# A change to a kernel

A Trainium2 kernel in raw Bass for eight cores. Each change is traced through the code before it is run; then its result is given, and at the end why.

## The inputs

From the reference program:

~~~python
kernel_name = 'mk_seq_postln_d1_jaxref_4096_8fc910'
def setup_inputs(seed: int = 0):
    np.random.seed(seed)
    _w = jnp.asarray
    def _L0_attn_setup():
        import jax, jax.numpy as jnp
        import numpy as np
        import math
        D_MODEL = 2048
        D_STATE = 16
        EXPAND = 2
        D_INNER = D_MODEL * EXPAND
        DT_RANK = math.ceil(D_MODEL / 16)
        BATCH, SEQ_LEN = (2, 512)
        key = jax.random.key(seed)
        ks = jax.random.split(key, 6)
        x = jax.random.normal(ks[0], (BATCH, SEQ_LEN, D_INNER), dtype=jnp.float32)
        A_log = jnp.log(jax.random.uniform(ks[1], (D_INNER, D_STATE), minval=0.5, maxval=16.0, dtype=jnp.float32))
        D = jnp.ones((D_INNER,), dtype=jnp.float32)
        x_proj_w = 0.02 * jax.random.normal(ks[2], (DT_RANK + 2 * D_STATE, D_INNER), dtype=jnp.float32)
        dt_init_std = DT_RANK ** (-0.5)
        dt_proj_w = jax.random.uniform(ks[3], (D_INNER, DT_RANK), minval=-dt_init_std, maxval=dt_init_std, dtype=jnp.float32)
        dt = jnp.exp(jax.random.uniform(ks[4], (D_INNER,), dtype=jnp.float32) * (math.log(0.1) - math.log(0.001)) + math.log(0.001))
        dt = jnp.clip(dt, 0.0001, None)
        dt_proj_b = dt + jnp.log(-jnp.expm1(-dt))
        return {'x': x, 'A_log': A_log, 'D': D, 'x_proj_w': x_proj_w, 'dt_proj_w': dt_proj_w, 'dt_proj_b': dt_proj_b}
    _L0_attn_in = _L0_attn_setup()
    def _L0_ffn_setup():
        import jax, jax.numpy as jnp
        import numpy as np
        QMAX = 127.0
        key = jax.random.key(seed)
        k1, k2 = jax.random.split(key)
        input_act = jax.random.normal(k1, (4, 2048, 4096), dtype=jnp.float32)
        weight = jax.random.normal(k2, (4096, 4096), dtype=jnp.float32) * 0.02
        return {'input_act': input_act, 'weight': weight}
    _L0_ffn_in = _L0_ffn_setup()
    _d = {
        "L0_attn_x": _L0_attn_in["x"],
        "L0_attn_A_log": _L0_attn_in["A_log"],
        "L0_attn_D": _L0_attn_in["D"],
        "L0_attn_x_proj_w": _L0_attn_in["x_proj_w"],
        "L0_attn_dt_proj_w": _L0_attn_in["dt_proj_w"],
        "L0_attn_dt_proj_b": _L0_attn_in["dt_proj_b"],
        "L0_ffn_weight": _L0_ffn_in["weight"],
    }
    _x0 = _d["L0_attn_x"]
    _d["L0_attn_x"] = jax.random.normal(jax.random.fold_in(jax.random.key(seed), 1), (4, 2048, 4096), dtype=_x0.dtype)
    del _x0
    return _d
~~~

## The kernel

This version passes the check below. Parts that the changes do not touch are left out, as marked.

~~~python
from contextlib import ExitStack
import numpy as np
import concourse.bass as bass
import concourse.mybir as mybir
from concourse.bass_utils import run_bass_kernel_spmd
F32 = mybir.dt.float32
BF16 = mybir.dt.bfloat16
F16 = mybir.dt.float16
AF = mybir.ActivationFunctionType
OP = mybir.AluOpType
AX = mybir.AxisListType
MAGIC = 1536.0
EPS = 1e-5
def _build(D, P, L, N, R):
    assert D == 4096 and P == 1024 and L == 1024 and N == 16 and R == 128
    T = P + L
    NT = D // 128
    G = NT * N
    NC8 = L // 128
    XP = R + 2 * N
    NB = D // 128
    NJ = D // 512
    nc = bass.Bass("TRN2", target_bir_lowering=False)
    def dram_in(name, shape, dt=F32):
        return nc.dram_tensor(name, shape, dt, kind="ExternalInput").ap()
    xT = dram_in("xT", [D, T])
    x_own = dram_in("x_own", [L, D])
    alog_in = dram_in("alog", [128, NT * N])
    dvec_in = dram_in("dvec", [128, NT])
    dtb_in = dram_in("dtb", [128, NT])
    xpw_in = dram_in("xpw", [128, NT * XP])
    dtw_in = dram_in("dtw", [R, D])
# ... lines 33 to 44 stand in the diff
            return es.enter_context(nc.semaphore(name))
        l_small, l_xw, l_dw = sem("l_small"), sem("l_xw"), sem("l_dw")
        l_x = [sem(f"l_x{k}") for k in range(4)]
        l_cst, l_C = sem("l_cst"), sem("l_C")
        l_xt = [sem(f"l_xt{k}") for k in range(2)]
        l_yst = [sem(f"l_yst{k}") for k in range(2)]
        l_xe = [sem(f"l_xe{k}") for k in range(2)]
# ... lines 52 to 66 stand in the diff
        v_z, v_nm, v_am, v_qs = sem("v_z"), sem("v_nm"), sem("v_am"), sem("v_qs")
        v_wam, v_wqs, v_ev = sem("v_wam"), sem("v_wqs"), sem("v_ev")
        v_tiny = sem("v_tiny")
        v_asc, v_fo, v_r = sem("v_asc"), sem("v_fo"), sem("v_r")
        v_var, v_n = sem("v_var"), sem("v_n")
        a_A, a_xc, a_dtin = sem("a_A"), sem("a_xc"), sem("a_dtin")
# ... lines 73 to 78 stand in the diff
        def sb(stack, name, cols, dt=F32, parts=128):
            return stack.enter_context(nc.sbuf_tensor(name, [parts, cols], dt))
        def pst(stack, name, cols, dt=F32):
# ... lines 82 to 87 stand in the diff
        damax = sb(es, "damax", NC8)
        dqs = sb(es, "dqs", NC8)
        dssq = sb(es, "dssq", NC8)
        dlnv = sb(es, "dlnv", NC8)
        drstd = sb(es, "drstd", NC8)
        asc = sb(es, "asc", NC8)
        wamax = sb(es, "wamax", NB)
        wrec = sb(es, "wrec", NB)
        wqs = sb(es, "wqs", NB)
        wsc = sb(es, "wsc", NB)
        rsum = sb(es, "rsum", NC8 * NJ)
        rssq = sb(es, "rssq", NC8 * NJ)
        fst = sb(es, "fst", NC8 * 8)
        esAD = ExitStack()
        dtin = sb(esAD, "dtin", T, BF16)
        dtw16 = sb(esAD, "dtw16", D, BF16)
# ... lines 104 to 110 left out
        dwf = sb(esX, "dwf", D)
        xld = [sb(esX, f"xld{k}", T) for k in range(4)]
        xb = [sb(esX, f"xb{k}", T, BF16) for k in range(4)]
        ps_dtin = pst(esX, "ps_dtin", T)
        ps_bc = pst(esX, "ps_bc", T)
# ... lines 116 to 121 left out
        Crep = sb(esD, "Crep", N * L, BF16)
# ... lines 123 to 129 left out
        x16 = [sb(esD, f"x16{k}", L, BF16) for k in range(2)]
        dD = [sb(esD, f"dD{k}", 128, BF16) for k in range(2)]
        Er = [sb(esD, f"Er{k}", P, BF16) for k in range(3)]
        dAr = [sb(esD, f"dAr{k}", L, BF16) for k in range(3)]
        hr = [sb(esD, f"hr{k}", L, BF16) for k in range(3)]
        gr = [sb(esD, f"gr{k}", L, BF16) for k in range(3)]
        carry = sb(esD, "carry", 2 * N)
        y16 = sb(esD, "y16", L, BF16)
        yT16 = [sb(esD, f"yT16{k}", L, BF16) for k in range(2)]
        ps_P = pst(esD, "ps_P", P)
        ps_O = pst(esD, "ps_O", L)
        ps_y = pst(esD, "ps_y", L)
        ps_dt = pst(esD, "ps_dt", 512)
        ps_tr = pst(esD, "ps_tr", 1024, BF16)
        esD.close()
        esAD.close()
        esF = ExitStack()
        xqT = sb(esF, "xqT", NT * L, BF16)
        slab = [sb(esF, f"slab{k}", NT * 512, BF16) for k in range(2)]
        Wn = [sb(esF, f"Wn{k}", D) for k in range(2)]
# ... lines 150 to 165 stand in the diff
                tr_at[("y", i - 1)] = len(tr_at)
            if i + 1 < NT:
# ... lines 168 to 177 stand in the diff
            sp.dma_start(out=xwf[:], in_=xpw_in[:]).then_inc(l_xw, 16)
            sp.dma_start(out=alog[:], in_=alog_in[:]).then_inc(l_small, 16)
            sp.dma_start(out=dtb[:], in_=dtb_in[:]).then_inc(l_small, 16)
# ... lines 181 to 186 stand in the diff
                    if i % 2 == 0:
                        sp.wait_ge(v_xc, (i - 4) // 2 + 1)
                    else:
                        sp.wait_ge(a_xc, (i - 4) // 2 + 1)
                sp.dma_start(out=xld[k][:], in_=xT[i * 128 : (i + 1) * 128, :]).then_inc(l_x[k], 16)
# ... lines 192 to 200 left out
            for q in range(4):
                sp.dma_start(
                    out=Crep[:, q * 4 * L : (q + 1) * 4 * L],
                    in_=bass.AP(c_hbm.tensor, q * 4 * L, [[0, 128], [1, 4 * L]]),
                ).then_inc(l_C, 16)
            for i in range(NT):
# ... lines 207 to 210 left out
                if i >= 1:
                    sp.wait_ge(a_tr, tr_at[("y", i - 1)] + 1)
                    sp.dma_start(
                        out=bass.AP(yT_hbm.tensor, (i - 1) * 128, [[D, 128], [128 * D, NC8], [1, 128]]),
# ... lines 215 to 218 left out
            sp.dma_start(
                out=bass.AP(yT_hbm.tensor, i * 128, [[D, 128], [128 * D, NC8], [1, 128]]),
# ... lines 221 to 225 left out
            def load_x(tt):
                if tt >= 2:
                    sp.wait_ge(l_dst[tt % 2], 16 * (tt // 2))
                    sp.wait_ge(a_q, tt - 1)
                sp.dma_start(out=xe[tt % 2], in_=x_own[tt * 128 : (tt + 1) * 128, :]).then_inc(l_xe[tt % 2], 16)
            def load_y(tt):
# ... lines 232 to 323 stand in the diff
        def _(pe):
            pe.wait_ge(v_xw, 1)
            for i in range(NT):
                if i % 2 == 0:
                    pe.wait_ge(v_xc, i // 2 + 1)
# ... lines 329 to 333 left out
                for c in range(T // 512):
                    mm = pe.matmul(ps_bc[0 : 2 * N, c * 512 : (c + 1) * 512],
                                   xw16[:, i * XP + R : (i + 1) * XP],
                                   xb[i % 4][:, c * 512 : (c + 1) * 512], start=(i == 0), stop=(i == NT - 1))
                mm.then_inc(p_xproj, 1)
            pe.wait_ge(v_bc, 1)
            for c in range(2 * NC8):
                mm = pe.matmul(ps_tr[:, c * 32 : (c + 1) * 32], bcS[:, c * 128 : (c + 1) * 128],
                               identb[0:32, 0:32], is_transpose=True, start=True, stop=True)
            mm.then_inc(p_bt, 1)
# ... lines 344 to 352 left out
            def transpose_u(i, half):
# ... lines 354 to 359 left out
                for c in range(NC8):
                    mm = pe.matmul(ps_tr[:, c * 128 : (c + 1) * 128],
                                   ubuf[:, half * P + c * 128 : half * P + (c + 1) * 128], identb[:],
                                   is_transpose=True, start=True, stop=True)
                mm.then_inc(p_tr, 1)
            def transpose_y(i):
                pe.wait_ge(a_tr, tr_at[("y", i)])
                pe.wait_ge(a_y, i + 1)
                for c in range(NC8):
                    mm = pe.matmul(ps_tr[:, c * 128 : (c + 1) * 128], y16[:, c * 128 : (c + 1) * 128],
                                   identb[:], is_transpose=True, start=True, stop=True)
                mm.then_inc(p_tr, 1)
            def dbx_prefix(g):
# ... lines 373 to 379 left out
                for c in range(NC8):
                    o = (n * NC8 + c) * 128
                    mm = pe.matmul(ps_P[:, c * 128 : (c + 1) * 128], uT[i % 2][:, c * 128 : (c + 1) * 128],
                                   diagP[:, o : o + 128], start=True, stop=True)
                mm.then_inc(p_P, 1)
            def dbx_own(g):
# ... lines 386 to 395 left out
                for c in range(NC8):
                    o = (n * NC8 + c) * 128
                    mm = pe.matmul(ps_O[:, c * 128 : (c + 1) * 128],
                                   uT[i % 2][:, P + c * 128 : P + (c + 1) * 128],
                                   diagO[:, o : o + 128], start=True, stop=True)
                mm.then_inc(p_O, 1)
            def sum_states(g):
# ... lines 403 to 412 left out
                for c in range(L // 512):
                    mm = pe.matmul(ps_y[:, c * 512 : (c + 1) * 512], identb[:],
                                   gr[g % 3][:, c * 512 : (c + 1) * 512], start=False, stop=(n == N - 1))
                mm.then_inc(p_ns, 1)
# ... lines 417 to 421 left out
            for g in range(G):
                i, n = divmod(g, N)
# ... lines 424 to 447 left out
            def transpose_q(tt, grp):
                k = kE(tt, grp)
                if grp == 0:
                    pe.wait_ge(a_q, tt + 1)
# ... lines 452 to 458 stand in the diff
                k = kW(b, grp)
                if grp == 0:
                    pe.wait_ge(a_wq, b + 1)
# ... lines 462 to 468 stand in the diff
                q = jg * NC8 + tt
                if jg == 0:
                    n = 16 + (2 * (tt - 3) if tt >= 4 else 0)
                    pe.wait_ge(v_ev, n)
                    pe.wait_ge(a_ev, n)
# ... lines 474 to 510 stand in the diff
                if i >= 4:
                    act.wait_ge(p_xproj, i - 3)
                act.activation(xb[i % 4][:], xld[i % 4][:], AF.Copy).then_inc(a_xc, 1)
            act.wait_ge(p_xproj, NT)
            act.activation(dtin[:, 0:1024], ps_dtin[:, 0:1024], AF.Copy).then_inc(a_dtin, 1)
            def exp_dt(i, c):
# ... lines 517 to 519 left out
                act.activation(ebuf[:, (c % 2) * 512 : (c % 2 + 1) * 512], ps_dt[:], AF.Exp,
                               bias=dtb[:, i : i + 1]).then_inc(a_exp, 1)
            def ln_dt(i, half):
                act.wait_ge(a_exp, 4 * i + 2 * half + 2)
                if half == 0:
                    act.activation(dts[i % 2][:, 0:P], ebuf[:], AF.Ln, bias=1.0,
                                   accum_out=tot[i % 2][:]).then_inc(a_ln, 1)
                else:
                    act.activation(dts[i % 2][:, P:T], ebuf[:], AF.Ln, bias=1.0).then_inc(a_ln, 1)
            def diag_D(i):
                if i >= 2:
                    act.wait_ge(p_ns, N * (i - 2) + 1)
                act.activation(dD[i % 2][:], identb[:], AF.Copy, scale=dvec[:, i : i + 1]).then_inc(a_dd, 1)
            def evac_u(i, half):
# ... lines 534 to 539 left out
                act.activation(uT[i % 2][:, half * P : (half + 1) * P], ps_tr[:], AF.Copy).then_inc(a_tr, 1)
            def evac_y(i):
# ... lines 542 to 544 left out
                act.activation(y16[:], ps_y[:], AF.Copy).then_inc(a_y, 1)
            def evac_yT(i):
# ... lines 547 to 549 left out
                act.activation(yT16[i % 2][:], ps_tr[:], AF.Copy).then_inc(a_tr, 1)
            def decay_prefix(g):
# ... lines 552 to 556 left out
                act.activation(Er[g % 3][:], dts[i % 2][:, 0:P], AF.Exp,
                               scale=A_sb[:, g : g + 1]).then_inc(a_E, 1)
            def decay_own(g):
# ... lines 560 to 564 left out
                act.activation(dAr[g % 3][:], dts[i % 2][:, P:T], AF.Exp,
                               scale=A_sb[:, g : g + 1]).then_inc(a_dA, 1)
# ... lines 567 to 581 left out
            for g in range(G):
                i, n = divmod(g, N)
# ... lines 584 to 601 left out
                        diag_D(i + 1)
                    if n == 13:
                        evac_u(i + 1, 1)
            evac_y(NT - 1)
# ... lines 606 to 614 stand in the diff
                               bias=eps_sb[:]).then_inc(a_rs, 1)
                act.wait_ge(a_rs, 2 * tt + 1)
# ... lines 617 to 628 stand in the diff
                dst = bass.AP(xqT, grp * 8 * L + tt * 128, [[NT * L, 128], [L, 8], [1, 128]])
                act.activation(dst, ps_T[k % 2][:].rearrange("p (a b) -> p a b", b=128), AF.Copy,
                               bias=-MAGIC).then_inc(a_ev, 1)
            def evac_W(b, grp):
                k = kW(b, grp)
                act.wait_ge(p_T, k + 1)
                if b >= 4 and b < 8:
                    act.wait_ge(l_dst[0], 16 * 4)
                    act.wait_ge(l_dst[1], 16 * 4)
# ... lines 638 to 648 stand in the diff
                quant_x(tt)
                quant_W(tt)
                evac_q(tt, 1)
# ... lines 652 to 684 stand in the diff
            def step(ins):
                ins.then_inc(v_tiny, 1)
                tiny[0] += 1
                v.wait_ge(v_tiny, tiny[0])
# ... lines 689 to 706 left out
            for n in range(N):
                for c in range(NC8):
                    o = (n * NC8 + c) * 128
                    ins = v.tensor_scalar_mul(diagP[:, o : o + 128], identb[:], BT[:, c * 32 + n : c * 32 + n + 1])
# ... lines 711 to 717 left out
            def reverse_sum(i):
                v.wait_ge(a_ln, 2 * i + 1)
                v.wait_ge(g_u, 2 * i + 1)
                nc.vector.tensor_tensor_scan(dts[i % 2][:, 0:P], ones[:], dts[i % 2][:, 0:P], tot[i % 2][:],
                                             OP.mult, OP.subtract).then_inc(v_R, 1)
            def last_state(g):
                v.wait_ge(a_E, g + 1)
                v.wait_ge(p_P, g + 1)
                nc.vector.scalar_tensor_tensor(Er[g % 3][:], Er[g % 3][:], 1.0, ps_P[:], OP.mult, OP.mult,
                                               accum_out=carry[:, g % 32 : g % 32 + 1]).then_inc(v_P, 1)
            def scan(g):
# ... lines 729 to 733 left out
                nc.vector.tensor_tensor_scan(hr[g % 3][:], dAr[g % 3][:], ps_O[:], carry[:, g % 32 : g % 32 + 1],
                                             OP.mult, OP.add).then_inc(v_O, 1)
# ... lines 736 to 745 left out
            def add_y(tt):
                v.wait_ge(l_xe[tt % 2], 16 * (tt // 2 + 1))
                v.wait_ge(l_ye, 16 * (tt + 1))
                nc.vector.scalar_tensor_tensor(xe[tt % 2], xe[tt % 2], 1.0, ye[:], OP.mult, OP.add,
                                               accum_out=zsum[:, tt : tt + 1]).then_inc(v_z, 1)
                v.wait_ge(v_z, tt + 1)
                v.tensor_scalar_mul(nmean[:, tt : tt + 1], zsum[:, tt : tt + 1], -1.0 / D).then_inc(v_nm, 1)
            def absmax_d(tt):
# ... lines 754 to 758 left out
                v.tensor_scalar_mul(dqs[:, tt : tt + 1], dqs[:, tt : tt + 1], 127.0).then_inc(v_qs, 1)
            def act_scale(tt):
                v.wait_ge(a_rs, 2 * tt + 2)
                nc.vector.scalar_tensor_tensor(asc[:, tt : tt + 1], damax[:, tt : tt + 1], 1.0 / 127.0,
                                               drstd[:, tt : tt + 1], OP.mult, OP.mult).then_inc(v_asc, 1)
            def absmax_W(b):
                v.wait_ge(l_W[b % 2], 16 * (b // 2 + 1))
                v.reduce_max(wamax[:, b : b + 1], Wn[b % 2][:], axis=AX.X,
                             apply_absolute_value=True).then_inc(v_wam, 1)
                v.wait_ge(v_wam, b + 1)
                step(v.reciprocal(wrec[:, b : b + 1], wamax[:, b : b + 1]))
                v.tensor_scalar_mul(wsc[:, b : b + 1], wamax[:, b : b + 1], 1.0 / 127.0)
                v.tensor_scalar_mul(wqs[:, b : b + 1], wrec[:, b : b + 1], 127.0).then_inc(v_wqs, 1)
            def evac_q(tt, grp):
                k = kE(tt, grp)
                v.wait_ge(p_T, k + 1)
                dst = bass.AP(xqT, grp * 8 * L + tt * 128, [[NT * L, 128], [L, 8], [1, 128]])
                v.tensor_scalar_add(dst, ps_T[k % 2][:].rearrange("p (a b) -> p a b", b=128),
                                    -MAGIC).then_inc(v_ev, 1)
            def evac_W(b, grp):
                k = kW(b, grp)
                v.wait_ge(p_T, k + 1)
                if b >= 4 and b < 8:
                    v.wait_ge(l_dst[0], 16 * 4)
                    v.wait_ge(l_dst[1], 16 * 4)
                dst = bass.AP(slab[(b // 4) % 2], grp * 8 * 512 + (b % 4) * 128, [[NT * 512, 128], [512, 8], [1, 128]])
                v.tensor_scalar_add(dst, ps_T[k % 2][:].rearrange("p (a b) -> p a b", b=128),
                                    -MAGIC).then_inc(v_ev, 1)
# ... lines 787 to 802 stand in the diff
                absmax_d(tt)
                if tt >= 1:
                    evac_q(tt - 1, 0)
                    evac_q(tt - 1, 2)
                    evac_W(tt - 1, 0)
                    evac_W(tt - 1, 2)
                    act_scale(tt - 1)
            for tt in range(4, 8):
# ... lines 811 to 813 left out
                if tt == 4:
                    evac_W(3, 0)
                    evac_W(3, 2)
                absmax_d(tt)
# ... lines 818 to 860 stand in the diff
            g_.wait_ge(l_dw, 16)
            g_.tensor_copy(dtw16[:], dwf[:]).then_inc(g_dw, 1)
            def make_u(i, half):
                g_.wait_ge(a_ln, 2 * i + half + 1)
                if half == 0:
                    g_.wait_ge(l_xt[i % 2], 16 * (i // 2 + 1))
                if i >= 1:
                    g_.wait_ge(p_tr, tr_at[("u", i - 1, half)] + 1)
                g_.tensor_tensor(ubuf[:, half * P : (half + 1) * P], dts[i % 2][:, half * P : (half + 1) * P],
                                 xt[i % 2][:, half * P : (half + 1) * P], OP.mult).then_inc(g_u, 1)
            def cast_x(i):
                if i >= 2:
                    g_.wait_ge(p_ns, N * (i - 2) + 1)
                g_.tensor_copy(x16[i % 2][:], xt[i % 2][:, P:T]).then_inc(g_x, 1)
# ... lines 875 to 877 left out
            g_.wait_ge(v_BT, 1)
            for n in range(8, N):
                for c in range(NC8):
                    o = (n * NC8 + c) * 128
                    k = (NC8 + c) * 32 + n
                    ins = g_.tensor_scalar(diagO[:, o : o + 128], identb[:], BT[:, k : k + 1], 1.0, OP.mult, OP.mult)
                ins.then_inc(g_dg, 1)
            g_.wait_ge(l_C, 64)
            for g in range(G):
                i, n = divmod(g, N)
                g_.wait_ge(v_O, g + 1)
                if g >= 3:
                    g_.wait_ge(p_ns, g - 2)
                g_.tensor_tensor(gr[g % 3][:], hr[g % 3][:], Crep[:, n * L : (n + 1) * L], OP.mult).then_inc(g_c, 1)
# ... lines 892 to 896 left out
                    if n == 10:
                        cast_x(i + 1)
            def centre(tt):
                g_.wait_ge(v_nm, tt + 1)
# ... lines 901 to 918 stand in the diff
           L0_attn_dt_proj_w, L0_attn_dt_proj_b, L0_ffn_weight):
    import ml_dtypes
    x = np.ascontiguousarray(np.asarray(L0_attn_x, dtype=np.float32))
    B, Tfull, Dm = x.shape
    A_log = np.asarray(L0_attn_A_log, np.float32)
    N = A_log.shape[1]
    R = np.asarray(L0_attn_dt_proj_w).shape[1]
    P = Tfull // 2
    L = Tfull // 2
    NT = Dm // 128
    key = (Dm, P, L, N, R)
    if key not in _NC_CACHE:
        _NC_CACHE[key] = _build(Dm, P, L, N, R)
    nc = _NC_CACHE[key]
    def by_tile(a):
        a = np.asarray(a, np.float32).reshape(NT, 128, -1)
        return np.ascontiguousarray(a.transpose(1, 0, 2).reshape(128, -1))
    alog = by_tile(A_log)
    dvec = by_tile(L0_attn_D)
    dtb = by_tile(L0_attn_dt_proj_b)
    xpw = by_tile(np.asarray(L0_attn_x_proj_w, np.float32).T)
    dtw = np.ascontiguousarray(np.asarray(L0_attn_dt_proj_w, np.float32).T)
# ... lines 941 to 946 stand in the diff
        xT = np.zeros((Dm, P + L), np.float32)
        if h == 1:
            xT[:, 0:P] = x[b, 0:P].T
        xT[:, P:] = x[b, h * L : (h + 1) * L].T
# ... lines 951 to 957 stand in the diff
    for c in range(8):
        b, h = c // 2, c % 2
        out[b, h * L : (h + 1) * L] = res.results[c]["out"]
    return out
~~~

## The check

Each version is built for the chip and then run in the instruction-level simulator with its race detector on. The run must end, and the outputs must be finite and agree with the reference within bounds. A version can fail by a data race, a semaphore race, a deadlock, NaN or inf, wrong values, a read of memory that it has not written, or a refusal by the build. The simulator fills memory that was never written with NaN and refuses most reads of bytes that still belong to an earlier tile. The race detector takes semaphore waits and drains, with what follows from them, as order. Queue order serves between TensorE's matmuls and transposes, except in the row-tile case below; on another engine it does not order a compute instruction's write after an earlier compute instruction's read, whatever the distance. It also counts as data races, when nothing orders them, two engines on one PSUM bank and 32-partition quadrant, reads included; two matmuls from different row tiles of one tiling mode into one bank and quadrant; and two Pool instructions in which different Q7 cores both read or both write the same 16 partitions, the cores being counted from each operand's start partition. A wait on an engine's compute instruction covers its earlier compute instructions. Most reads of SBUF or PSUM bytes last written under another tensor's name are refused, padding included.

## Change 1, to the kernel above

~~~diff
--- before.py
+++ after.py
@@ -33,12 +33,12 @@
     W_in = dram_in("W", [D, D])
     identb_in = dram_in("identb", [128, 128], BF16)
     identh_in = dram_in("identh", [128, 128], F16)
+    identf_in = dram_in("identf", [128, 128])
     out_hbm = nc.dram_tensor("out", [L, D], F32, kind="ExternalOutput").ap()
     c_hbm = nc.dram_tensor("c_st", [N, L], BF16).ap()
     yT_hbm = nc.dram_tensor("yT_st", [L, D], BF16).ap()
     d_hbm = nc.dram_tensor("d_st", [L, D], F32).ap()
     r_hbm = nc.dram_tensor("r_st", [L, D], F32).ap()
-    wsc_hbm = nc.dram_tensor("wsc_st", [D], F32).ap()
     es = ExitStack()
     with es:
         def sem(name):
@@ -52,15 +52,14 @@
         l_ye = sem("l_ye")
         l_dst = [sem(f"l_dst{k}") for k in range(2)]
         l_W = [sem(f"l_W{k}") for k in range(2)]
-        l_ws, l_wr = sem("l_ws"), [sem(f"l_wr{k}") for k in range(2)]
-        l_dch = [sem(f"l_dch{k}") for k in range(3)]
-        l_rst = [sem(f"l_rst{k}") for k in range(3)]
+        l_dch = [sem(f"l_dch{k}") for k in range(4)]
+        l_rst = [sem(f"l_rst{k}") for k in range(4)]
         l_rl = [sem(f"l_rl{k}") for k in range(4)]
         l_out = [sem(f"l_out{k}") for k in range(4)]
         p_xproj, p_bt = sem("p_xproj"), sem("p_bt")
         p_dtp, p_tr = sem("p_dtp"), sem("p_tr")
         p_P, p_O, p_ns = sem("p_P"), sem("p_O"), sem("p_ns")
-        p_T, p_F = sem("p_T"), sem("p_F")
+        p_T, p_F, p_w = sem("p_T"), sem("p_F"), sem("p_w")
         v_xw, v_xc, v_A, v_bc, v_dtin = sem("v_xw"), sem("v_xc"), sem("v_A"), sem("v_bc"), sem("v_dtin")
         v_BT, v_dg = sem("v_BT"), sem("v_dg")
         v_R, v_P, v_O = sem("v_R"), sem("v_P"), sem("v_O")
@@ -73,6 +72,7 @@
         a_exp, a_ln, a_dd = sem("a_exp"), sem("a_ln"), sem("a_dd")
         a_E, a_dA, a_y, a_tr = sem("a_E"), sem("a_dA"), sem("a_y"), sem("a_tr")
         a_ssq, a_rs, a_q = sem("a_ssq"), sem("a_rs"), sem("a_q")
+        a_wr = sem("a_wr")
         a_wq, a_ev, a_sq, a_fr = sem("a_wq"), sem("a_ev"), sem("a_sq"), sem("a_fr")
         g_dw, g_u, g_x, g_c = sem("g_dw"), sem("g_u"), sem("g_x"), sem("g_c")
         g_dg, g_d, g_eps = sem("g_dg"), sem("g_d"), sem("g_eps")
@@ -82,6 +82,7 @@
             return stack.enter_context(nc.psum_tensor(name, [128, cols], dt))
         identb = sb(es, "identb_sb", 128, BF16)
         identh = sb(es, "identh_sb", 128, F16)
+        identf = sb(es, "identf_sb", 128)
         eps_sb = sb(es, "eps_sb", 1)
         zsum = sb(es, "zsum", NC8)
         nmean = sb(es, "nmean", NC8)
@@ -150,16 +151,16 @@
         ye = sb(esF, "ye", D, BF16)
         qb = [sb(esF, f"qb{k}", D, F16) for k in range(2)]
         o16 = [sb(esF, f"o16{k}", 512, F16) for k in range(2)]
-        dch = [sb(esF, f"dch{k}", 512) for k in range(3)]
+        dch = [sb(esF, f"dch{k}", 512) for k in range(4)]
         wscR = [sb(esF, f"wscR{k}", 512) for k in range(2)]
         sqj = [sb(esF, f"sqj{k}", 512, BF16) for k in range(2)]
         ps_T = [pst(esF, f"ps_T{k}", 1024, F16) for k in range(2)]
-        ps_F = [pst(esF, f"ps_F{k}", 512) for k in range(6)]
+        ps_F = [pst(esF, f"ps_F{k}", 512) for k in range(5)]
+        ps_W = pst(esF, "ps_W", 512)
         esF.close()
         xe = [slab[1][:, k * 2 * D : (k + 1) * 2 * D].bitcast(F32) for k in range(2)]
-        wq16 = [Wn[k][:].bitcast(F16)[:, 0:D] for k in range(2)]
-        rl = [slab[0][:, k * 2 * D : (k + 1) * 2 * D].bitcast(F32) for k in range(2)]
-        rl += [Wn[k][:] for k in range(2)]
+        rl = [Wn[k][:] for k in range(2)]
+        rl += [slab[0][:, k * 2 * D : (k + 1) * 2 * D].bitcast(F32) for k in range(2)]
         tr_at = {("u", 0, 0): 0, ("u", 0, 1): 1}
         for i in range(NT):
             if i >= 1:
@@ -168,10 +169,14 @@
                 tr_at[("u", i + 1, 0)] = len(tr_at)
                 tr_at[("u", i + 1, 1)] = len(tr_at)
         tr_at[("y", NT - 1)] = len(tr_at)
+        def sE(tt):
+            return 2 * tt if tt < 4 else tt + 4
+        def sW(b):
+            return 2 * b + 1 if b < 4 else b + 8
         def kE(tt, grp):
-            return 8 * tt + grp if tt < 4 else 32 + 4 * (tt - 4) + grp
+            return 4 * sE(tt) + grp
         def kW(b, grp):
-            return 8 * b + 4 + grp if b < 4 else 48 + 4 * (b - 4) + grp
+            return 4 * sW(b) + grp
         blk = es.enter_context(nc.Block())
         @blk.sync
         def _(sp):
@@ -181,6 +186,7 @@
             sp.dma_start(out=dvec[:], in_=dvec_in[:]).then_inc(l_small, 16)
             sp.dma_start(out=identb[:], in_=identb_in[:]).then_inc(l_small, 16)
             sp.dma_start(out=identh[:], in_=identh_in[:]).then_inc(l_small, 16)
+            sp.dma_start(out=identf[:], in_=identf_in[:]).then_inc(l_small, 16)
             for i in range(NT):
                 k = i % 4
                 if i >= 4:
@@ -232,92 +238,31 @@
                 if tt >= 1:
                     sp.wait_ge(v_z, tt)
                 sp.dma_start(out=ye[:], in_=yT_hbm[tt * 128 : (tt + 1) * 128, :]).then_inc(l_ye, 16)
-            def load_W(b):
-                if b >= 2:
-                    sp.wait_ge(p_T, kW(b - 2, 3) + 1)
-                sp.dma_start(out=Wn[b % 2][:], in_=W_in[b * 128 : (b + 1) * 128, :]).then_inc(l_W[b % 2], 16)
-            def store_wsc(b):
-                sp.wait_ge(v_wqs, b + 1)
-                sp.dma_start(out=bass.AP(wsc_hbm.tensor, b * 128, [[1, 128], [1, 1]]),
-                             in_=wsc[:, b : b + 1]).then_inc(l_ws, 16)
-            def load_wscR(jg):
-                sp.wait_ge(l_ws, 16 * 4 * (jg + 1))
-                if jg >= 2:
-                    sp.wait_ge(v_fo, 8 * (jg - 1))
-                sp.dma_start(out=wscR[jg % 2][:],
-                             in_=bass.AP(wsc_hbm.tensor, jg * 512, [[0, 128], [1, 512]])).then_inc(l_wr[jg % 2], 16)
-            def load_dch(q):
-                jg, tt = divmod(q, NC8)
-                if q >= 3:
-                    sp.wait_ge(l_rst[q % 3], 16 * (q // 3))
-                    sp.wait_ge(a_sq, q - 2)
-                sp.wait_ge(l_dst[tt % 2], 16 * (tt // 2 + 1))
-                sp.dma_start(out=dch[q % 3][:],
-                             in_=bass.AP(d_hbm.tensor, tt * 128 * D + jg * 512, [[D, 128], [1, 512]])
-                             ).then_inc(l_dch[q % 3], 16)
+            def load_r(tt):
+                q = NC8 * (NJ - 2) + tt
+                sp.wait_ge(l_rst[q % 4], 16 * (q // 4 + 1))
+                if tt < 2:
+                    sp.wait_ge(a_wq, NB)
+                elif tt < 4:
+                    sp.wait_ge(p_F, NC8 * (NJ - 1))
+                else:
+                    sp.wait_ge(l_out[tt % 4], 16)
+                sp.dma_start(out=rl[tt % 4][:, 0 : D - 512],
+                             in_=r_hbm[tt * 128 : (tt + 1) * 128, 0 : D - 512]).then_inc(l_rl[tt % 4], 16)
             load_x(0)
             sp.wait_ge(l_yst[0], 16 * (NT // 2))
             sp.wait_ge(l_yst[1], 16 * (NT // 2))
             load_y(0)
-            load_W(0)
-            load_x(1)
-            load_W(1)
+            for b in range(2):
+                sp.dma_start(out=Wn[b][:], in_=W_in[b * 128 : (b + 1) * 128, :]).then_inc(l_W[b], 16)
+                if b == 0:
+                    load_x(1)
             load_y(1)
-            load_x(2)
-            load_y(2)
-            store_wsc(0)
-            load_W(2)
-            load_x(3)
-            load_y(3)
-            store_wsc(1)
-            load_W(3)
-            load_x(4)
-            load_y(4)
-            store_wsc(2)
-            store_wsc(3)
-            load_wscR(0)
-            load_dch(0)
-            load_x(5)
-            load_y(5)
-            load_dch(1)
-            load_x(6)
-            load_y(6)
-            load_dch(2)
-            load_x(7)
-            load_y(7)
-            load_W(4)
-            load_W(5)
-            for q in range(NC8 * NJ):
-                jg, tt = divmod(q, NC8)
-                if jg == 0:
-                    if tt == 4:
-                        store_wsc(4)
-                    if tt == 5:
-                        store_wsc(5)
-                        load_W(6)
-                    if tt == 6:
-                        store_wsc(6)
-                        load_W(7)
-                    if tt == 7:
-                        store_wsc(7)
-                        load_wscR(1)
-                        load_W(8)
-                        load_W(9)
-                if q + 3 < NC8 * NJ:
-                    load_dch(q + 3)
-                if jg >= 1 and jg + 1 < NJ and tt % 2 == 1:
-                    b = 4 * (jg + 1) + tt // 2
-                    store_wsc(b)
-                    if b + 2 < NB:
-                        load_W(b + 2)
-                    if tt == 7:
-                        load_wscR(jg + 1)
+            for tt in range(2, NC8):
+                load_x(tt)
+                load_y(tt)
             for tt in range(NC8):
-                q = NC8 * (NJ - 1) + tt
-                sp.wait_ge(l_rst[q % 3], 16 * (q // 3 + 1))
-                if tt >= 4:
-                    sp.wait_ge(l_out[tt % 4], 16)
-                sp.dma_start(out=rl[tt % 4], in_=r_hbm[tt * 128 : (tt + 1) * 128, :]).then_inc(l_rl[tt % 4], 16)
+                load_r(tt)
             for k in range(4):
                 sp.wait_ge(l_out[k], 32)
         @blk.tensor
@@ -452,7 +397,7 @@
                 free_T(k)
                 for c in range(8):
                     o = (grp * 8 + c) * 128
-                    mm = pe.matmul(ps_T[k % 2][:, c * 128 : (c + 1) * 128], qb[tt % 2][:, o : o + 128], identh[:],
+                    mm = pe.matmul(ps_T[k % 2][:, c * 128 : (c + 1) * 128], qb[sE(tt) % 2][:, o : o + 128], identh[:],
                                    is_transpose=True, start=True, stop=True)
                 mm.then_inc(p_T, 1)
             def transpose_W(b, grp):
@@ -462,7 +407,7 @@
                 free_T(k)
                 for c in range(8):
                     o = (grp * 8 + c) * 128
-                    mm = pe.matmul(ps_T[k % 2][:, c * 128 : (c + 1) * 128], wq16[b % 2][:, o : o + 128], identh[:],
+                    mm = pe.matmul(ps_T[k % 2][:, c * 128 : (c + 1) * 128], qb[sW(b) % 2][:, o : o + 128], identh[:],
                                    is_transpose=True, start=True, stop=True)
                 mm.then_inc(p_T, 1)
             def ffn(jg, tt):
@@ -474,37 +419,51 @@
                 elif tt == 0:
                     pe.wait_ge(v_ev, 24 + 8 * jg)
                     pe.wait_ge(a_ev, 24 + 8 * jg)
-                if q >= 6:
-                    pe.wait_ge(v_fo, q - 5)
+                if q >= 5:
+                    pe.wait_ge(v_fo, q - 4)
                 for kt in range(NT):
-                    mm = pe.matmul(ps_F[q % 6][:], xqT[:, kt * L + tt * 128 : kt * L + (tt + 1) * 128],
+                    mm = pe.matmul(ps_F[q % 5][:], xqT[:, kt * L + tt * 128 : kt * L + (tt + 1) * 128],
                                    slab[jg % 2][:, kt * 512 : (kt + 1) * 512], start=(kt == 0), stop=(kt == NT - 1))
                 mm.then_inc(p_F, 1)
+            def spread_scale(jg):
+                pe.wait_ge(v_wqs, 4 * jg + 4)
+                if jg >= 1:
+                    pe.wait_ge(a_wr, jg)
+                for c in range(4):
+                    b = 4 * jg + c
+                    mm = pe.matmul(ps_W[:, c * 128 : (c + 1) * 128], wsc[:, b : b + 1].to_broadcast([128, 128]),
+                                   identf[:], is_transpose=True, start=True, stop=True)
+                mm.then_inc(p_w, 1)
             for tt in range(4):
                 for grp in range(4):
                     transpose_q(tt, grp)
                 for grp in range(4):
                     transpose_W(tt, grp)
+            spread_scale(0)
             for tt in range(4):
                 ffn(0, tt)
                 for grp in range(4):
                     transpose_q(4 + tt, grp)
             for tt in range(4, 8):
-                ffn(0, tt)
                 for grp in range(4):
                     transpose_W(tt, grp)
+                if tt == 7:
+                    spread_scale(1)
+                ffn(0, tt)
             for jg in range(1, NJ):
                 for tt in range(NC8):
-                    ffn(jg, tt)
                     if jg + 1 < NJ:
                         b = 4 * (jg + 1) + tt // 2
                         transpose_W(b, 2 * (tt % 2))
                         transpose_W(b, 2 * (tt % 2) + 1)
+                        if tt == 7:
+                            spread_scale(jg + 1)
+                    ffn(jg, tt)
         @blk.scalar
         def _(act):
             act.add_instruction(mybir.InstLoadActFuncSet(
                 name=nc.get_next_instruction_name(), act_func_set_id=6))
-            act.wait_ge(l_small, 16 * 5)
+            act.wait_ge(l_small, 16 * 6)
             act.activation(alog[:], alog[:], AF.Exp).then_inc(a_A, 1)
             for i in range(1, NT, 2):
                 act.wait_ge(l_x[i % 4], 16 * (i // 4 + 1))
@@ -606,9 +565,9 @@
             evac_yT(NT - 1)
             def row_scale(tt):
                 act.wait_ge(g_d, tt + 1)
-                if tt >= 2:
-                    act.wait_ge(p_T, kE(tt - 2, 3) + 1)
-                act.activation(qb[tt % 2][:].bitcast(BF16), xe[tt % 2], AF.Square,
+                if sE(tt) >= 2:
+                    act.wait_ge(p_T, 4 * (sE(tt) - 1))
+                act.activation(qb[sE(tt) % 2][:].bitcast(BF16), xe[tt % 2], AF.Square,
                                accum_out=dssq[:, tt : tt + 1]).then_inc(a_ssq, 1)
                 act.wait_ge(a_ssq, tt + 1)
                 act.activation(dlnv[:, tt : tt + 1], dssq[:, tt : tt + 1], AF.Ln, scale=1.0 / D,
@@ -617,12 +576,18 @@
                 act.activation(drstd[:, tt : tt + 1], dlnv[:, tt : tt + 1], AF.Exp, scale=-0.5).then_inc(a_rs, 1)
             def quant_x(tt):
                 act.wait_ge(v_qs, tt + 1)
-                act.activation(qb[tt % 2][:], xe[tt % 2], AF.Copy, scale=dqs[:, tt : tt + 1],
+                act.activation(qb[sE(tt) % 2][:], xe[tt % 2], AF.Copy, scale=dqs[:, tt : tt + 1],
                                bias=MAGIC).then_inc(a_q, 1)
             def quant_W(b):
                 act.wait_ge(v_wqs, b + 1)
-                act.activation(wq16[b % 2], Wn[b % 2][:], AF.Copy, scale=wqs[:, b : b + 1],
+                if sW(b) >= 2:
+                    act.wait_ge(p_T, 4 * (sW(b) - 1))
+                act.activation(qb[sW(b) % 2][:], Wn[b % 2][:], AF.Copy, scale=wqs[:, b : b + 1],
                                bias=MAGIC).then_inc(a_wq, 1)
+                if b + 2 < NB:
+                    act.wait_ge(a_wq, b + 1)
+                    act.dma_start(out=Wn[b % 2][:],
+                                  in_=W_in[(b + 2) * 128 : (b + 3) * 128, :]).then_inc(l_W[b % 2], 16)
             def evac_q(tt, grp):
                 k = kE(tt, grp)
                 act.wait_ge(p_T, k + 1)
@@ -638,11 +603,27 @@
                 dst = bass.AP(slab[(b // 4) % 2], grp * 8 * 512 + (b % 4) * 128, [[NT * 512, 128], [512, 8], [1, 128]])
                 act.activation(dst, ps_T[k % 2][:].rearrange("p (a b) -> p a b", b=128), AF.Copy,
                                bias=-MAGIC).then_inc(a_ev, 1)
+            def scale_rows(jg):
+                act.wait_ge(p_w, jg + 1)
+                if jg >= 2:
+                    act.wait_ge(v_fo, NC8 * (jg - 1))
+                act.activation(wscR[jg % 2][:], ps_W[:], AF.Copy).then_inc(a_wr, 1)
             def square_r(q):
+                jg, tt = divmod(q, NC8)
                 act.wait_ge(v_r, q + 1)
                 if q >= 2:
                     act.wait_ge(a_sq, q - 1)
-                act.activation(sqj[q % 2][:], dch[q % 3][:], AF.Square, accum_out=rssq[:, q : q + 1]).then_inc(a_sq, 1)
+                src = rl[tt % 4][:, D - 512 : D] if jg == NJ - 1 else dch[q % 4][:]
+                act.activation(sqj[q % 2][:], src, AF.Square, accum_out=rssq[:, q : q + 1]).then_inc(a_sq, 1)
+            def final_scale(tt):
+                f = tt * 8
+                act.wait_ge(v_var, tt + 1)
+                act.activation(fst[:, f + 4 : f + 5], fst[:, f + 3 : f + 4], AF.Ln, bias=eps_sb[:]).then_inc(a_fr, 1)
+                act.wait_ge(a_fr, 2 * tt + 1)
+                act.activation(fst[:, f + 5 : f + 6], fst[:, f + 4 : f + 5], AF.Exp, scale=-0.5).then_inc(a_fr, 1)
+            def store_out(tt):
+                act.wait_ge(v_n, tt + 1)
+                act.dma_start(out=out_hbm[tt * 128 : (tt + 1) * 128, :], in_=rl[tt % 4]).then_inc(l_out[tt % 4], 16)
             act.wait_ge(g_eps, 1)
             for tt in range(4):
                 row_scale(tt)
@@ -652,33 +633,40 @@
                 evac_q(tt, 3)
                 evac_W(tt, 1)
                 evac_W(tt, 3)
+            scale_rows(0)
             for tt in range(4):
                 row_scale(4 + tt)
                 quant_x(4 + tt)
                 evac_q(4 + tt, 1)
                 evac_q(4 + tt, 3)
                 square_r(tt)
+            quant_W(4)
             for tt in range(4, 8):
-                quant_W(tt)
                 evac_W(tt, 1)
                 evac_W(tt, 3)
+                if tt == 7:
+                    scale_rows(1)
+                quant_W(tt + 1)
                 square_r(tt)
             for jg in range(1, NJ):
                 for tt in range(NC8):
+                    q = jg * NC8 + tt
                     if jg + 1 < NJ:
                         b = 4 * (jg + 1) + tt // 2
-                        if tt % 2 == 0:
-                            quant_W(b)
                         evac_W(b, 2 * (tt % 2) + 1)
-                    square_r(jg * NC8 + tt)
-            for tt in range(NC8):
-                f = tt * 8
-                act.wait_ge(v_var, tt + 1)
-                act.activation(fst[:, f + 4 : f + 5], fst[:, f + 3 : f + 4], AF.Ln, bias=eps_sb[:]).then_inc(a_fr, 1)
-                act.wait_ge(a_fr, 2 * tt + 1)
-                act.activation(fst[:, f + 5 : f + 6], fst[:, f + 4 : f + 5], AF.Exp, scale=-0.5).then_inc(a_fr, 1)
-                act.wait_ge(v_n, tt + 1)
-                act.dma_start(out=out_hbm[tt * 128 : (tt + 1) * 128, :], in_=rl[tt % 4]).then_inc(l_out[tt % 4], 16)
+                        if tt == 7:
+                            scale_rows(jg + 1)
+                        if tt % 2 == 1 and b + 1 < NB:
+                            quant_W(b + 1)
+                    square_r(q)
+                    if jg == NJ - 1:
+                        if tt >= 1:
+                            final_scale(tt - 1)
+                        if tt >= 2:
+                            store_out(tt - 2)
+            final_scale(NC8 - 1)
+            store_out(NC8 - 2)
+            store_out(NC8 - 1)
         @blk.vector
         def _(v):
             tiny = [0]
@@ -787,16 +775,41 @@
             def ffn_out(q):
                 jg, tt = divmod(q, NC8)
                 if tt == 0:
-                    v.wait_ge(l_wr[jg % 2], 16 * (jg // 2 + 1))
+                    v.wait_ge(a_wr, jg + 1)
                 if jg == 0:
                     v.wait_ge(v_asc, tt + 1)
                 v.wait_ge(p_F, q + 1)
-                nc.vector.scalar_tensor_tensor(o16[q % 2][:], ps_F[q % 6][:], asc[:, tt : tt + 1], wscR[jg % 2][:],
+                nc.vector.scalar_tensor_tensor(o16[q % 2][:], ps_F[q % 5][:], asc[:, tt : tt + 1], wscR[jg % 2][:],
                                                OP.mult, OP.mult).then_inc(v_fo, 1)
-                v.wait_ge(l_dch[q % 3], 16 * (q // 3 + 1))
+                v.wait_ge(l_dch[q % 4], 16 * (q // 4 + 1))
                 v.wait_ge(v_fo, q + 1)
-                nc.vector.scalar_tensor_tensor(dch[q % 3][:], dch[q % 3][:], drstd[:, tt : tt + 1], o16[q % 2][:],
+                dst = dch[q % 4][:]
+                if jg == NJ - 1:
+                    dst = rl[tt % 4][:, D - 512 : D]
+                    if tt < 2:
+                        v.wait_ge(a_wq, NB)
+                    elif tt < 4:
+                        v.wait_ge(p_F, NC8 * (NJ - 1))
+                    else:
+                        v.wait_ge(l_out[tt % 4], 16)
+                nc.vector.scalar_tensor_tensor(dst, dch[q % 4][:], drstd[:, tt : tt + 1], o16[q % 2][:],
                                                OP.mult, OP.add, accum_out=rsum[:, q : q + 1]).then_inc(v_r, 1)
+            def final_stats(tt):
+                f = tt * 8
+                v.wait_ge(v_r, NC8 * (NJ - 1) + tt + 1)
+                v.wait_ge(a_sq, NC8 * (NJ - 1) + tt + 1)
+                step(v.reduce_sum(fst[:, f : f + 1], bass.AP(rsum, tt, [[NC8 * NJ, 128], [NC8, NJ]]), axis=AX.X))
+                step(v.tensor_scalar_mul(fst[:, f : f + 1], fst[:, f : f + 1], 1.0 / D))
+                step(v.reduce_sum(fst[:, f + 1 : f + 2], bass.AP(rssq, tt, [[NC8 * NJ, 128], [NC8, NJ]]), axis=AX.X))
+                step(v.tensor_tensor(fst[:, f + 2 : f + 3], fst[:, f : f + 1], fst[:, f : f + 1], OP.mult))
+                nc.vector.scalar_tensor_tensor(fst[:, f + 3 : f + 4], fst[:, f + 1 : f + 2], 1.0 / D,
+                                               fst[:, f + 2 : f + 3], OP.mult, OP.subtract).then_inc(v_var, 1)
+            def final_norm(tt):
+                f = tt * 8
+                v.wait_ge(a_fr, 2 * tt + 2)
+                v.wait_ge(l_rl[tt % 4], 16 * (tt // 4 + 1))
+                v.tensor_scalar(rl[tt % 4], rl[tt % 4], fst[:, f : f + 1], fst[:, f + 5 : f + 6],
+                                OP.subtract, OP.mult).then_inc(v_n, 1)
             for tt in range(4):
                 add_y(tt)
                 absmax_W(tt)
@@ -818,43 +831,33 @@
                 act_scale(tt - 1)
                 if tt >= 5:
                     ffn_out(tt - 5)
+            absmax_W(4)
             evac_q(7, 0)
             evac_q(7, 2)
             act_scale(7)
-            absmax_W(4)
             ffn_out(3)
             for tt in range(4, 8):
-                ffn_out(tt)
+                absmax_W(tt + 1)
                 evac_W(tt, 0)
                 evac_W(tt, 2)
-                absmax_W(tt + 1)
+                ffn_out(tt)
             for jg in range(1, NJ):
                 for tt in range(NC8):
                     q = jg * NC8 + tt
                     if jg + 1 < NJ:
                         b = 4 * (jg + 1) + tt // 2
-                        if tt % 2 == 1 and b + 1 < NB:
+                        evac_W(b, 2 * (tt % 2))
+                        if tt % 2 == 0 and b + 1 < NB:
                             absmax_W(b + 1)
-                        ffn_out(q)
-                        evac_W(b, 2 * (tt % 2))
-                    else:
-                        ffn_out(q)
-            for tt in range(NC8):
-                f = tt * 8
-                v.wait_ge(v_r, NC8 * (NJ - 1) + tt + 1)
-                v.wait_ge(a_sq, NC8 * (NJ - 1) + tt + 1)
-                step(v.reduce_sum(fst[:, f : f + 1], bass.AP(rsum, tt, [[NC8 * NJ, 128], [NC8, NJ]]), axis=AX.X))
-                step(v.tensor_scalar_mul(fst[:, f : f + 1], fst[:, f : f + 1], 1.0 / D))
-                step(v.reduce_sum(fst[:, f + 1 : f + 2], bass.AP(rssq, tt, [[NC8 * NJ, 128], [NC8, NJ]]), axis=AX.X))
-                step(v.tensor_tensor(fst[:, f + 2 : f + 3], fst[:, f : f + 1], fst[:, f : f + 1], OP.mult))
-                nc.vector.scalar_tensor_tensor(fst[:, f + 3 : f + 4], fst[:, f + 1 : f + 2], 1.0 / D,
-                                               fst[:, f + 2 : f + 3], OP.mult, OP.subtract).then_inc(v_var, 1)
-            for tt in range(NC8):
-                f = tt * 8
-                v.wait_ge(a_fr, 2 * tt + 2)
-                v.wait_ge(l_rl[tt % 4], 16 * (tt // 4 + 1))
-                v.tensor_scalar(rl[tt % 4], rl[tt % 4], fst[:, f : f + 1], fst[:, f + 5 : f + 6],
-                                OP.subtract, OP.mult).then_inc(v_n, 1)
+                    ffn_out(q)
+                    if jg == NJ - 1:
+                        if tt >= 1:
+                            final_stats(tt - 1)
+                        if tt >= 2:
+                            final_norm(tt - 2)
+            final_stats(NC8 - 1)
+            final_norm(NC8 - 2)
+            final_norm(NC8 - 1)
         @blk.gpsimd
         def _(g_):
             g_.memset(eps_sb[:], EPS).then_inc(g_eps, 1)
@@ -901,18 +904,36 @@
                 g_.tensor_scalar(xe[tt % 2], xe[tt % 2], 1.0, nmean[:, tt : tt + 1], OP.mult, OP.add).then_inc(g_d, 1)
                 g_.wait_ge(g_d, tt + 1)
                 g_.dma_start(out=d_hbm[tt * 128 : (tt + 1) * 128, :], in_=xe[tt % 2]).then_inc(l_dst[tt % 2], 16)
+            def load_dch(q):
+                jg, tt = divmod(q, NC8)
+                if q - 4 >= NC8 * (NJ - 1):
+                    g_.wait_ge(v_r, q - 3)
+                elif q >= 4:
+                    g_.wait_ge(l_rst[q % 4], 16 * (q // 4))
+                    g_.wait_ge(a_sq, q - 3)
+                g_.wait_ge(l_dst[tt % 2], 16 * (tt // 2 + 1))
+                g_.dma_start(out=dch[q % 4][:],
+                             in_=bass.AP(d_hbm.tensor, tt * 128 * D + jg * 512, [[D, 128], [1, 512]])
+                             ).then_inc(l_dch[q % 4], 16)
             def store_r(q):
                 jg, tt = divmod(q, NC8)
                 g_.wait_ge(v_r, q + 1)
                 g_.dma_start(out=bass.AP(r_hbm.tensor, tt * 128 * D + jg * 512, [[D, 128], [1, 512]]),
-                             in_=dch[q % 3][:]).then_inc(l_rst[q % 3], 16)
-            for tt in range(5):
+                             in_=dch[q % 4][:]).then_inc(l_rst[q % 4], 16)
+            for tt in range(4):
                 centre(tt)
-            for tt in range(5, 8):
+            for q in range(3):
+                load_dch(q)
+            for tt in range(4, 8):
                 centre(tt)
-                store_r(tt - 5)
+                if tt >= 5:
+                    store_r(tt - 5)
+                load_dch(tt - 1)
             for q in range(3, NC8 * NJ):
-                store_r(q)
+                if q < NC8 * (NJ - 1):
+                    store_r(q)
+                if q + 4 < NC8 * NJ and q + 4 > 6:
+                    load_dch(q + 4)
     return nc
 _NC_CACHE = {}
 def kernel(L0_attn_x, L0_attn_A_log, L0_attn_D, L0_attn_x_proj_w,
@@ -941,6 +962,7 @@
     Wm = np.ascontiguousarray(np.asarray(L0_ffn_weight, np.float32))
     identb = np.eye(128, dtype=np.float32).astype(ml_dtypes.bfloat16)
     identh = np.eye(128, dtype=np.float16)
+    identf = np.eye(128, dtype=np.float32)
     in_maps = []
     for c in range(8):
         b, h = c // 2, c % 2
@@ -951,7 +973,7 @@
         in_maps.append({
             "xT": xT, "x_own": np.ascontiguousarray(x[b, h * L : (h + 1) * L]),
             "alog": alog, "dvec": dvec, "dtb": dtb, "xpw": xpw, "dtw": dtw, "W": Wm,
-            "identb": identb, "identh": identh,
+            "identb": identb, "identh": identh, "identf": identf,
         })
     res = run_bass_kernel_spmd(nc, in_maps, core_ids=list(range(8)))
     out = np.empty((B, Tfull, Dm), np.float32)
~~~

### Trace

1. Diff, in order.
   - `identf_in`, `identf` (128 fp32 columns) and a sixth `l_small` load are added. `wsc_hbm`, `l_ws` and `l_wr` go.
   - `dch`, `l_dch` and `l_rst` grow from 3 to 4. `p_w` and `a_wr` are new. `ps_F` goes from 6 to 5, and `ps_W` is new.
   - `wq16` goes and W is quantized into `qb`. `rl` becomes Wn, Wn, slab[0], slab[0]. `sE` and `sW` give sequence numbers.
   - SP loses the W traffic after the first two loads, and the wsc and dch traffic; `load_r` fetches 3584 columns.
   - PE gains `spread_scale` and puts W transposes before each `ffn`.
   - ACT issues the W loads after the first two and gains `scale_rows`, `final_scale` and `store_out`.
   - DVE writes the last block into `rl`, and the final norm is interleaved.
   - Pool takes `load_dch`.

2. Space. esF in bytes: xqT 65536, slabs 65536, Wn 32768, ye 8192, qb 16384, o16 2048, dch 8192, wscR 4096, sqj 2048, in all 204800. The persistent tensors come to about 2592 with `identf`. The sum 207392 is under about 208 KiB. The esD total cannot be formed, and its growth is 512. PSUM: 2 + 5 + 1 = 8 banks.

3. Is the broadcast transpose legal and correct? `wsc[:, b : b + 1].to_broadcast([128, 128])` is the stationary operand, fp32 in SBUF with an in-partition step of 0. `identf` is fp32, and `ps_W` is fp32 with 128 columns per call, 512 in one bank. The Trainium skill (PSUM) has transposes write the input dtype uncast. out[j, p] = in[p, j] = wsc[p], so column c*128+p holds the scale of W row (4jg+c)*128+p, the same order as the slab columns. The wsc write comes before the `v_wqs` instruction on DVE, so `pe.wait_ge(v_wqs, 4 * jg + 4)` covers it. `identf` arrives before ACT's `16 * 6`, and PE follows ACT through `a_q`. Whether an unprinted line on another engine waits for `l_small` at 80 cannot be seen.

4. `ps_W` and `wscR` reuse. `spread_scale(jg)` waits for `a_wr` >= jg, so the previous copy is finished. `scale_rows(2)` waits for `v_fo` >= 8, so all readers of block 0 are done. `ffn_out` waits for `a_wr` >= jg+1. Bank 7 was `ps_tr`; its last reader, `evac_yT(31)`, precedes `quant_x(0)` on ACT, which PE waited for. Nothing is open here.

5. `qb` rotation. kE(4)=32, kE(7)=44, kW(0)=4, kW(4)=48: unchanged, so `free_T` (unprinted) sees the same k. Step s reuses the buffer of s-2, whose transposes end at p_T = 4(s-1). row_scale(1): s=2, p_T>=4. quant_W(1): s=3, p_T>=8. row_scale(4): s=8, p_T>=28. quant_W(4): s=12, p_T>=44. quant_W(8): s=16, p_T>=60. All match. The Square and the quantizing write to one `qb` are separated by `act.wait_ge(a_ssq, tt + 1)`.

6. Can the tighter two-buffer use deadlock at the start? row_scale(1) needs k=0..3. k=2 needs DVE's evac_q(0,0), which follows add_y(1), absmax_W(1) and absmax_d(1). These need load_x(1) (no slot wait), load_y(1) (v_z>=1), the initial W(1) and Pool's centre(1), none of them on ACT's trip 1. absmax_W(2) needs the load issued in quant_W(0); absmax_W(3) needs quant_W(1), whose p_T>=8 needs DVE's trip-1 evacuations. These come earlier in each stream.

7. Wn reload. ACT waits for `a_wq` >= b+1 before the DMA, and quant_W(b) waited for `v_wqs` >= b+1, after the DVE reduce. l_W[b%2] reaches 16*(b//2+1). No second load is in flight on one semaphore.

8. Middle trips, jg=0, tt=4..7. PE transposes W(4) (a_wq>=5), then does ffn(0,4) (v_ev>=18). DVE does absmax_W(5), evac_W(4,0/2), ffn_out(4). ACT does evac_W(4,1/3), quant_W(5), square_r(4). At tt=7 PE's spread_scale(1) needs v_wqs>=8, given at DVE tt=6. ACT's quant_W(8) needs v_wqs>=9, given by DVE's absmax_W(8) at the start of tt=7, and W(8) was loaded after quant_W(6). The trips close. slab[1] over `xe`: transpose_W(4) follows quant_W(4), hence quant_x(7), and `l_dst` is waited for.

9. jg=1: does moving transposes ahead of ffn overwrite a slab in use? W(8) goes to slab[0], last read by ffn(0,7), which precedes transpose_W(8,0) on PE; the skill says matmuls complete in program order. ffn(1,0) waits for 32 in `v_ev`, being 16+8+8. quant_W(9) at tt=1 needs absmax_W(9) from tt=0. scale_rows(2) needs v_wqs>=12 from tt=4. absmax_W(12) at tt=6 uses the load after quant_W(10) at tt=3. `ps_F`: q=5 waits for v_fo>=1, which frees slot 0.

10. `dch` on Pool. load_dch(3) follows centre(4). load_dch(4) waits for l_rst[0]>=16, a_sq>=1, l_dst[0]>=48. square_r(0) needs v_r>=1 from DVE tt=5, before add_y(6), so Pool stopping ahead of centre(6) makes no cycle; ACT's evac_q(4,3) also needs only DVE trip 5 (lines 811 to 813 are unprinted, the place of evac_q there is presumed). load_dch(11) waits for a_sq>=8, and that square has DVE tt=7 behind it. q=56..59 still wait for l_rst at 16*14; q=60 waits for v_r>=57, enough because the last block's square reads `rl`. The final load is q=63, at loop q=59.

11. `rl` in jg=7. Wn slots wait for a_wq>=32; quant_W(31) is issued at jg=6, tt=5. The slab[0] slots wait for p_F>=56, the end of the jg=6 readers. The load takes columns 0..3583, DVE writes 3584..4095: disjoint. load_r(0) waits for l_rst[0] at 16*13, that is stores up to q=48; q=52 is stored only after load_dch(52) saw that count, so it is unambiguous. For tt=4 it is 16*14, and 14 stores exist per slot.

12. Tail cycle? ffn_out(60) waits for l_out[0]>=16. store_out(0) is issued at ACT tt=2, needing v_n>=1 from final_norm(0) at DVE tt=2, which needs final_scale(0) at ACT tt=1 and v_var>=1 from DVE tt=1. ffn_out(63) needs store_out(3) at ACT tt=5, with final_norm(3) at DVE tt=5 and final_scale(4) from final_stats(4) at DVE tt=5. No cycle. final_norm overwrites after the square, since final_stats waited for `a_sq`. SP's load_r(4) waits for l_out[0]; l_rl[0] reaches 32 for tt=4.

13. Same-engine hazards on DVE. Rewriting o16[q%2] comes after the wait v_fo>=q, whose instruction follows the read of q-2. `fst` steps each wait through `step`. final_stats reads rsum and rssq after v_r and a_sq.

14. Forecast. No fault is found in the printed lines. The riskiest new access is the DVE write into `rl[tt%4][:, D-512:D]`, closed by `v.wait_ge(a_wq, NB)`, the p_F count and `l_out`. Next is the fp32 broadcast transpose, closed by `v_wqs` and `a_wr`. Residual doubt lies in unprinted `l_small` waits and in the builder's view of the step-0 stationary operand. A pass is expected.

Verdict before the run: it passes the check (chance of passing: 84 in 100).

### Result

The version passed the check. It also gave the right result on a Trainium2 chip.

## Why change 1 passed

A near version deadlocked:

~~~text
DeadlockException: Deadlock detected!
simulate(): machine quiescent with 5 timeline(s) still parked — deadlock:
  Core 0: PL is stuck at I-27891 (EventSemaphore, just before kernel.py:913): l_rst0 (Sem124) is 224 and must be >= 240. Everything found on this core that adds to it has run; PL I-27868 (DMACopy, kernel.py:919) is the last in program order.
  Core 0: DVE is stuck at I-25532 (EventSemaphore, just before kernel.py:795): l_dch0 (Sem120) is 240 and must be >= 256. PL I-27894 (DMACopy, kernel.py:913) would add 16, but comes 3 instructions after I-27891, where PL is stuck.
[cut]
~~~

From that version to this one:

~~~diff
--- before.py
+++ after.py
@@ -907,5 +907,7 @@
             def load_dch(q):
                 jg, tt = divmod(q, NC8)
-                if q >= 4:
+                if q - 4 >= NC8 * (NJ - 1):
+                    g_.wait_ge(v_r, q - 3)
+                elif q >= 4:
                     g_.wait_ge(l_rst[q % 4], 16 * (q // 4))
                     g_.wait_ge(a_sq, q - 3)
~~~

The easiest place to break was the reuse of `dch` in the last block. Pool stores only `if q < NC8 * (NJ - 1)`, that is q below 56, so each `l_rst` slot ends at 14 stores, 224. For q = 60 to 63 the count `16 * (q // 4)` would be 240.

The near version waited for that count for every q from 4 on. Its message shows it: Pool is stuck with `l_rst0` at 224 and needs 240. DVE then waits for `l_dch0` at 256, the sixteenth load of slot 0, while it holds 240, the fifteen loads q = 0 to 56. That load is the one behind Pool's wait, and no store of q = 56 exists.

Here `if q - 4 >= NC8 * (NJ - 1):` selects `g_.wait_ge(v_r, q - 3)` for q = 60 to 63, counts 57 to 60. That is also enough to free the buffer. DVE's sum is the last reader of `dch` at q-4, because it writes into `rl` and the square reads `rl` as well. q = 56 to 59 still wait for 224, which the stores of q = 52 to 55 supply.

The rule comes from the code and the message: a wait must not ask for an increment whose instruction was dropped.

The trace in hindsight. The forecast was right. Step 10 decided it: it separates q = 56 to 59, at 16*14, from q = 60, at `v_r` 57, and says why that wait is enough. Step 11 recounts the 14 stores per slot, and step 12 follows the `l_out` waits of the last block.

Step 3 left open the unprinted `l_small` waits, step 5 leaned on the unprinted `free_T`, and step 10 presumed the place of an `evac_q` in left-out lines. The pass settles, in the simulator, that none of these makes a fault, and that the builder takes the step-0 stationary operand. The separate chip run gave the right result with that operand.

To carry over. When a change drops the last stores or loads of a ring of buffers, recount each semaphore's final value and compare it with every later wait on it. A wait that replaces one of these must cover the last real reader of the slot.
